# Multi-head attention with coherence weighting and top-two routing over eight experts

A Trainium2 kernel in raw Bass, and a series of changes to it. Each change is traced through the code, then its result is given.

The kernel runs eight batches through attention and then through the experts that are picked for each row. A software-pipelined loop of 16 slots per batch is written once for each engine: Tensor fills score banks, a value bank and two shared `misc` banks, Scalar and Vector empty them, and Pool does in-place updates, fp16 splits and indirect DMAs. `PLAN` places the small products in slots, and `USES` gives each its `misc` side and turn, so that `misc_ready` and `misc_read` can be waited for by count. A tail loop, whose first tiles are started in the last block's slots, then loads row tiles of `TS` = 256 by transposing DMA into two `x_parts` buffers and runs three expert layers on each. All order between engines comes from semaphores that are waited for at explicit counts.

## The inputs

The reference program's inputs, by name, type and shape:

~~~text
x: float32 [8, 512, 256]
cond_256: float32 [8, 64]
L0_cond_Wqkv: float32 [768, 256]
L0_cond_bqkv: float32 [768]
L0_cond_Wout: float32 [256, 256]
L0_cond_bout: float32 [256]
L0_cond_Wc1: float32 [256, 320]
L0_cond_bc1: float32 [256]
L0_cond_Wc2: float32 [16, 256]
L0_cond_bc2: float32 [16]
L0_cond_We1: float32 [256, 64]
L0_cond_be1: float32 [256]
L0_cond_We2: float32 [256, 256]
L0_cond_be2: float32 [256]
L0_cond_ln_g: float32 [256]
L0_cond_ln_b: float32 [256]
L1_cond_rms_w: float32 [256]
L1_cond_wg_W: float32 [256, 8]
L1_cond_wg_b: float32 [8]
L1_cond_gg_W: float32 [64, 8]
L1_cond_gg_b: float32 [8]
L1_cond_W1: float32 [8, 256, 512]
L1_cond_b1: float32 [8, 512]
L1_cond_W2: float32 [8, 512, 512]
L1_cond_b2: float32 [8, 512]
L1_cond_W3: float32 [8, 512, 256]
L1_cond_b3: float32 [8, 256]
~~~

## The kernel

This version passes the check below. Parts that the changes do not touch are left out, as marked.

~~~python
import math
from contextlib import ExitStack
import numpy as np
import concourse.bass as bass
from concourse import mybir
P = 128
B, S, E = 8, 512, 256
H, HD = 16, 16
CD = 64
NX, M = 8, 512
T = B * S
ET = E // P
TT = S // P
G = 4
NG = H // G
HW = 32
SUM = HD
PAIRS = H // 2
Q_PARTS = (0, 0, 1)
K_PARTS = (0, 1, 0)
STACK = HD * len(Q_PARTS)
ROW_HALF = P // 2
SHIFT_UNIT = 32768.0
UNIT_PAIR = float(np.full(2, SHIFT_UNIT, np.float16).view(np.float32)[0])
PSCALE = 8.0
COUPLING = 0.3 * 0.7
KEEP = 1.0 - COUPLING
SCALE = 1.0 / float(HD) ** 0.5
A_RING, B_RING = 3, 2
TS = 256
TILES_MAX = 2 * T // TS + NX - 1
CAP = T + TS
ROW = E + 16
VW = E + HD
CW, DEST = E, E + NX
PADS = (S + TS) // P
WEIGHTS = (ET + M // P) * M + M // P * E
LAYERS = {"w1": (0, M), "w2": (ET * M, M), "w3": ((ET + M // P) * M, E)}
HALF = WEIGHTS // 2
QUARTER = WEIGHTS // 4
WSCALE = 16.0
MT = M // P
SUB = TS // P
SNAPSHOT = B - 3
EARLY = (2 * (SNAPSHOT + 1) * S - NX * (TS - 1)) // TS + 1
UNROLLED = EARLY - 2
AHEAD = 3
# ... lines 48 to 51 left out
ALU = mybir.AluOpType
ACT = mybir.ActivationFunctionType
X = mybir.AxisListType.X
SHAPES = {
# ... lines 56 to 66 left out
PACKS = {
# ... lines 68 to 80 left out
INPUTS = packed()
FIRST_LOADS = ("wq", "wk")
SECOND_LOADS = ("small", "cond")
THIRD_LOADS = ("coh", "pe", "wo", "bv", "bo")
FOURTH_LOADS = ("field", "norm")
SPLIT = ("wq", "wk", "wc1x", "wv")
def program(nc, dram, out):
    with ExitStack() as ctx:
        def sb(name, shape, dt=F32):
            return ctx.enter_context(nc.sbuf_tensor(name, shape, dt))
        banks = [ctx.enter_context(nc.psum_tensor(f"bank{i}", [P, 512], F32)) for i in range(8)]
        xs = nc.dram_tensor("xs", [NX * CAP + TS, ROW], F32).ap()
        parts_dram = nc.dram_tensor("parts_dram", [2, 2 * E, S], F16).ap()
        model(nc, ctx, dram, sb, banks, xs, parts_dram, out)
def shaped(flat, shape):
    names = "abcd"[:len(shape) - 1]
    sizes = dict(zip(names[1:], shape[2:]))
    return flat if len(names) == 1 else flat.rearrange(f"p ({' '.join(names)}) -> p {' '.join(names)}", **sizes)
def carve(flat, at, shape):
    size = int(np.prod(shape[1:]))
    return shaped(flat[0:shape[0], at:at + size], shape)
def after(engine, semaphore, count):
    if not (isinstance(count, int) and count == 0):
        engine.wait_ge(semaphore, count)
SHIFTS_AT = {14: (0, 1), 2: (1, 0), 6: (2, 0), 10: (3, 0)}
PLAN = {
    0: [("coh", 0, 0)],
    1: [("ot", 3, -1), ("v", 0, 1)],
    2: [("at", 1, -1)],
    3: [("op", 0, -1)],
    4: [("op", 1, -1)],
    5: [("ot", 0, 0), ("op", 2, -1)],
    6: [("op", 3, -1)],
    7: [("vs", 0, 0), ("c1", 0, 1)],
    8: [("pj", 0, 2)],
    9: [("ot", 1, 0), ("v", 3, 1)],
    10: [("pj", 2, 2)],
    11: [("at", 0, 0), ("v", 1, 1)],
    12: [("pj", 1, 2), ("count", 0, -1)],
    13: [("ot", 2, 0), ("pj", 3, 2)],
    14: [("v", 2, 1)],
    15: [("c1", 1, 1)],
}
SETUP_PLAN = {-27: ["cond"], -18: ["wog"], -17: ["fp"], 1: ["fpT"], 2: ["gg"], 3: ["field"], 5: ["fa"]}
ROUTE_AT = {(9, 0): 0, (10, 1): 1, (11, 0): 2, (11, 1): 3, (12, 0): 4, (13, 1): 5}
SLOTS = NG * TT
BIAS_AT = {14: 14, 15: 15, 0: 16, 2: 18}
SENT_AT = {8: 0, 10: 1}
LEAD = 6
FIRST, LAST = -28, B * SLOTS
FINAL = (B - 1) * SLOTS
TAIL = {0: [("ot", 3)], 1: [("at", 1)], 2: [("op", 0), ("op", 1)], 3: [("op", 2), ("op", 3)], 7: [("count", 0)]}
TABLE_AT = {(FINAL - 2, 0): 0, (FINAL - 2, 1): 1, (FINAL - 1, 0): 2, (FINAL - 1, 1): 3,
            (FINAL, 0): 4, (FINAL, 1): 5, (FINAL + 1, 0): 6}
RANK_AT = {FINAL + 6 + 2 * n: (1 + n // 2, n % 2) for n in range(2 * AHEAD - 1)}
SPLIT_AT = {FINAL + 4 + n: (n // 4, n % 4) for n in range(4 * AHEAD)}
PROJECTIONS = (0, 2, 1, 3)
PARTS_AT = (10, 12, 14, 15)
WRITES = 16 * 2 * len(PARTS_AT)
def written_before(b):
    return WRITES * b - WRITES // 2 if b > 0 else 0
READS = 16 * 2 * 2 * len(Q_PARTS)
# ... lines 143 to 148 left out
def tasks(s):
    early = [(what, 0, 0) for what in SETUP_PLAN.get(s, [])]
    here = [(what, i, s // SLOTS + ahead) for what, i, ahead in PLAN[s % SLOTS]]
    return early + [t for t in here if 0 <= t[2] < B]
def tail_tasks(i):
    return [(what, n, B - 1) for what, n in TAIL.get(i, [])]
def uses():
    order = [t for s in range(FIRST, LAST) for t in shift_task(s) + tasks(s)]
    order += [t for i in sorted(TAIL) for t in tail_tasks(i)]
    return {t: (n % 2, n // 2) for n, t in enumerate(order)}
USES = uses()
def scored(s):
    return 0 <= s < B * SLOTS
def head_of(n, flip):
    return n ^ 1 if flip else n
def column(h):
    return h % 2 * 2 + h // 2
def model(nc, ctx, dram, sb, banks, xs, parts_dram, out):
    def sem(name):
        return ctx.enter_context(nc.semaphore(name))
    arena = sb("arena", [P, NX, 2, WEIGHTS], F16)
    def room(first, last):
        return arena[:, first:last, :, :].rearrange("p r c n -> p (r c n)")
# ... lines 172 to 254 left out
    NO = TILES_MAX + 2
# ... lines 256 to 262 left out
    def entry(name, i):
        late = not isinstance(i, int) or i >= EARLY
        return tables[late][name][0:1, bass.ds(i, 1)]
# ... lines 266 to 281 left out
    gates_kept = sem("gates_kept")
    squares, logit_link, logits_set, gate_exp = sem("squares"), sem("logit_link"), sem("logits_set"), sem("gate_exp")
    best_set, hot_set, row_link, picked_set = sem("best_set"), sem("hot_set"), sem("row_link"), sem("picked_set")
    v_set, vhalf_set, vpart_set = sem("v_set"), sem("vhalf_set"), sem("vpart_set")
    marked, placed, scattered = sem("marked"), sem("placed"), sem("scattered")
    slot_set = sem("slot_set")
    rows_kept, ends_set, filled = sem("rows_kept"), sem("ends_set"), sem("filled")
    link = sem("link")
    raw_in = [sem("raw_half0"), sem("raw_half1")]
    tile_in, tile_read = [sem(f"tile_in{i}") for i in range(2)], sem("tile_read")
    sent_high, sent_low = sem("sent_high"), sem("sent_low")
    made = [sem(f"layer{i}") for i in range(3)]
    full_set = [sem(f"full{i}") for i in range(2)]
    hi = [sem(f"hi{i}") for i in range(2)]
    lo = [sem(f"lo{i}") for i in range(2)]
    y_made, y_done, y_out = sem("y_made"), sem("y_done"), [sem("y_out0"), sem("y_out1")]
    tag_in = [sem(f"tag_in{i}") for i in range(2)]
    b3_in = sem("b3_in")
    split_hi, split_lo = sem("split_hi"), sem("split_lo")
    early_set, late_set = sem("early_set"), sem("late_set")
# ... lines 302 to 305 left out
    def turns(engine, body):
        for i in range(UNROLLED):
            body(i, i % 2, i // 2 + 1)
        engine.wait_ge(late_set, 1)
        with engine.Fori(0, (TILES_MAX - UNROLLED) // 2) as pair:
            body(2 * pair + UNROLLED, 1, pair + UNROLLED // 2 + 1)
            body(2 * pair + UNROLLED + 1, 0, pair + UNROLLED // 2 + 2)
    def raw_quarter(c):
        return raw[:, c // 2, c % 2 * QUARTER:(c % 2 + 1) * QUARTER]
    def split_rank(i):
        return i + AHEAD if isinstance(i, int) and i + AHEAD < NX else None
    def lows_before(rank, half):
        return 4 * (rank - 1) + 2 * half + 2
    def evicted(engine, t):
        side, no = USES[t]
        engine.wait_ge(misc_read[side], no + 1)
    @block.sync
    def _(sp):
        def load(names, done):
            for n in names:
                sp.dma_start(w[n][tuple(slice(None) for _ in w[n].shape)], dram[n]).then_inc(done, 16)
        def load_x(b):
            sp.dma_start(xT[:, :, :], dram["xT"][:, :, b * S:(b + 1) * S]).then_inc(x_in, 16)
# ... lines 329 to 347 left out
        def read_stack(b, j, pairs, done):
            for half in range(2):
                r = slice(half * ROW_HALF + j * HD, half * ROW_HALF + (j + 1) * HD)
                for stack, c, first in ((q, Q_PARTS[j], 0), (k, K_PARTS[j], E)):
                    here = parts_dram[c][first:first + E, :].rearrange("(i two d) n -> two d i n", two=2, d=HD)
                    sp.dma_start(stack[r, b % 2, pairs, :], here[half][:, pairs, :]).then_inc(done, 16)
        def store_shift(g, b):
            evicted(sp, ("mt", g, b))
# ... lines 356 to 359 left out
        def keep_rows(b):
            evicted(sp, ("op", 3, b))
            sp.dma_start(out[b * S:(b + 1) * S, :].rearrange("(t p) e -> p t e", p=P), rows[:, :, 0:E])\
                .then_inc(rows_kept, 16)
        def load_rank(rank, half):
            if rank > 0:
                sp.wait_ge(split_lo, lows_before(rank, half))
            e = sp.value_load(order[0:1, rank:rank + 1], min_val=0, max_val=NX - 1)
            here = dram["we"][:, bass.ds(e, 1), half * HALF:(half + 1) * HALF].rearrange("p a n -> p (a n)")
            sp.dma_start(raw[:, half, :], here).then_inc(raw_in[half], 16)
        def load_tile(i, par):
            row = sp.value_load(entry("row", i), min_val=0, max_val=NX * CAP)
            sp.dma_start(x_parts[1 - par][:, :, :, :].rearrange("p c e n -> p (c e) n"),
                         xs.bitcast(F16)[bass.ds(row, TS), 0:2 * E], transpose=True).then_inc(tile_in[par], 16)
        def load_tag(i, par):
            row = sp.value_load(entry("row", i), min_val=0, max_val=NX * CAP)
            sp.dma_start(tag[:, par, :, :], xs[bass.ds(row, TS), E:ROW].rearrange("(s p) n -> p s n", p=P)).then_inc(tag_in[par], 16)
        def fill(end):
            sp.dma_start(xs[bass.ds(end, S + TS), :].rearrange("(p r) n -> p r n", r=PADS), dram["pads"])\
                .then_inc(filled, 16)
        load(FIRST_LOADS[0:1], first_in)
        load_x(0)
        load(FIRST_LOADS[1:2], first_in)
# ... lines 383 to 386 left out
        for s in range(FIRST, LAST):
# ... lines 388 to 404 left out
            if s == -1:
                sp.dma_start(xs[NX * CAP:NX * CAP + TS, :].rearrange("(p r) n -> p r n", r=TS // P),
                             dram["pads"][:, 0:TS // P, :]).then_inc(filled, 16)
            if s == FINAL + 2:
                sp.wait_ge(early_set, 1)
# ... lines 410 to 417 left out
                load_tag(0, 0)
            if s == FINAL + 13:
                sp.wait_ge(xr_ready, TT * B)
                sp.wait_ge(fv_set, B)
                sp.wait_ge(coh_set, B)
                load_tile(1, 1)
        load_rank(AHEAD, 1)
        def body(i, par, nth):
            now, r = i if isinstance(i, int) else None, split_rank(i)
            sp.wait_ge(tile_read, i + 2)
            load_tile(i + 2, par)
            if now != 0:
                after(sp, y_done, i - 1)
                load_tag(i, par)
            if r is not None and r + 1 < NX:
                load_rank(r + 1, 0)
            if now == 0:
                evicted(sp, ("ot", 3, B - 1))
                sp.wait_ge(fv_set, B)
                sp.wait_ge(v_set, TT * B)
                sp.wait_ge(shift_in, 32 * B * NG)
                sp.dma_start(b3[:, :, :], dram["b3"]).then_inc(b3_in, 16)
            if r is not None and r + 1 < NX:
                load_rank(r + 1, 1)
            if now == 5:
                keep_rows(B - 1)
            if now is not None and 4 <= now < 8:
                sp.wait_ge(ends_set, 1)
                for e in range(2 * (i - 4), 2 * (i - 3)):
                    fill(sp.value_load(iend[0:1, e:e + 1], min_val=0, max_val=NX * CAP - S - TS))
            if now == UNROLLED - 1:
                sp.wait_ge(scattered, 16 * 2 * TT * B)
        turns(sp, body)
        for par in range(2):
            sp.wait_ge(tag_in[par], 16 * ((TILES_MAX + 1 - par) // 2))
            sp.wait_ge(tile_in[par], 16 * ((TILES_MAX + 3 - par) // 2))
        sp.wait_ge(rows_kept, 16 * B)
        sp.wait_ge(filled, 16 * (NX + 1))
    @block.gpsimd
    def _(pool):
        def split_x(b):
            pool.wait_ge(x_hi, b + 1)
            nc.gpsimd.tensor_tensor(x_low[:, b % 2, :, :], xT[:, :, :], x_high[:, b % 2, :, :], ALU.subtract)\
                .then_inc(x_lo, 1)
        def split_projection(i, b):
# ... lines 463 to 470 left out
        def fade(i, b):
            evicted(pool, ("ot", 2 * i + 1, b))
            c = slice(i * E // 2, (i + 1) * E // 2)
            pool.wait_ge(fv_set, b + 1)
            nc.gpsimd.tensor_tensor(att[:, :, c], att[:, :, c], fv[:, :, c], ALU.add).then_inc(faded, 1)
# ... lines 476 to 481 left out
        def bias_values(i, b):
            evicted(pool, ("v", i, b))
            pool.wait_ge(boc_set, 3)
            if i == 0 and b == 0:
                pool.wait_ge(third_in, 16 * len(THIRD_LOADS))
            here = v[:, b % 2, i, :, 0:HD]
            nc.gpsimd.tensor_tensor(here, here, bvx[:, :].rearrange("p (h d) -> p h d", d=HD), ALU.add).then_inc(v_set, 1)
# ... lines 489 to 509 left out
        def lower_logits(b):
            pool.wait_ge(best_set, b + 1)
            nc.gpsimd.tensor_tensor(logit[:, :, :], logit[:, :, :], best_logit[:, :, None].to_broadcast([P, TT, NX]),
                                    ALU.subtract).then_inc(logits_set, 1)
        def mark(b):
            pool.wait_ge(hot_set, b + 1)
            nc.gpsimd.tensor_tensor(both[:, :, :], hot[:, 0, :, :], hot[:, 1, :, :], ALU.add).then_inc(marked, 1)
# ... lines 517 to 533 left out
        def add_out_bias(i):
            nc.gpsimd.tensor_tensor(xr[:, i, 0:E], xr[:, i, 0:E], w["bo"][:, :], ALU.add).then_inc(xr_ready, 1)
        def targets(b):
# ... lines 537 to 539 left out
            pool.wait_ge(row_link, 2 * b + 2)
            pool.wait_ge(sent_low, 2 * (b + 1))
        def scatter(first, last):
            for n in range(first, last):
                i, t = divmod(n, TT)
                pool.indirect_dma_start(out=xs, out_offset=bass.IndirectOffsetOnAxis(ap=slot[:, i, t:t + 1], axis=0),
                                        in_=sent[:, t, :], in_offset=None).then_inc(scattered, 16)
        def take_hidden(which, i, par, nth=None):
            for m in range(MT):
                pool.wait_ge(hi[which], i * MT + m + 1)
                nc.gpsimd.tensor_tensor(hl[which][:, par, m, :], hf[which][:, m, :], hh[which][:, par, m, :],
                                        ALU.subtract).then_inc(lo[which], 1)
                if which == 1 and m == MT - 2 and not (isinstance(i, int) and i == 0):
                    pool.wait_ge(y_done, i)
                    after(pool, y_out[par], (nth - 1) * 16 * SUB)
        def scatter_result(par):
            for s in range(SUB):
                pool.indirect_dma_start(out=out, out_offset=bass.IndirectOffsetOnAxis(ap=y_dest[:, par, s:s + 1], axis=0),
                                        in_=y[:, par, s, :], in_offset=None, compute_op=ALU.add).then_inc(y_out[par], 16)
# ... lines 559 to 564 left out
        nc.gpsimd.memset(bvx[:, E + NX:VW], 0.0).then_inc(cleared, 1)
        nc.gpsimd.memset(high["wv"][:, :, E + NX:VW], 0.0).then_inc(cleared, 1)
        nc.gpsimd.memset(low["wv"][:, :, E + NX:VW], 0.0).then_inc(cleared, 1)
        pool.wait_ge(second_in, 16 * len(SECOND_LOADS))
        nc.gpsimd.tensor_copy(ident[:, :], w["ident"][:, :]).then_inc(cleared, 1)
        nc.gpsimd.tensor_scalar(region[:, :], w["count"][:, 0:NX], float(CAP), None, ALU.mult).then_inc(cleared, 1)
        nc.gpsimd.tensor_copy(tri16[:, :], w["tri"][:, :]).then_inc(cleared, 1)
        for s in range(FIRST, LAST):
            b, at = s // SLOTS, s % SLOTS
            if at == 2:
                if 0 <= b - 1 < B:
                    fade(1, b - 1)
                if 0 <= b < B:
                    evicted(pool, ("coh", 0, b))
                    nc.gpsimd.tensor_scalar(z[:, :, :], z[:, :, :], -88.0, None, ALU.max).then_inc(z_ready, 1)
            if at == 4 and 0 <= b < B:
                pool.wait_ge(ez_ready, b + 1)
                nc.gpsimd.tensor_scalar(coh[:, b % 2, :, :], ez[:, :, :], 1e-8 / KEEP, (1.0 + 1e-8) / KEEP,
                                        ALU.mult, ALU.add).then_inc(coh_set, 1)
            for t in tasks(s - 1):
                if t[0] == "v":
                    bias_values(t[1], t[2])
            if at == 5 and 0 < b + 2 < B:
                split_x(b + 2)
            if at == 6 and 0 <= b < B:
                sum_values(b)
            if at == 8:
                if 0 <= b - 1 < B:
# ... lines 593 to 621 left out
        take_hidden(0, 0, 0)
        def body(i, par, nth):
            now = i if isinstance(i, int) else None
            take_hidden(0, i + 1, 1 - par)
            if now == 1:
                fade(1, B - 1)
            elif now == 5:
                lower_logits(B - 1)
            take_hidden(1, i, par, nth)
            if now == 1:
                pool.wait_ge(rows_kept, 16 * (SNAPSHOT + 1))
            elif now == UNROLLED - 1:
                pool.wait_ge(rows_kept, 16 * B)
            if now != 0:
                scatter_result(1 - par)
            if now == 4:
                scale_logits(B - 1)
            elif now == 6:
                mark(B - 1)
            elif now == 7:
                weigh_rows(B - 1)
            elif now == 8:
                targets(B - 1)
                pool.wait_ge(filled, 16 * (NX + 1))
                scatter(0, 2)
            elif now == 9:
                scatter(2, 4)
            elif now == 10:
                scatter(4, 6)
            elif now == 11:
                scatter(6, 8)
        turns(pool, body)
        pool.wait_ge(y_done, TILES_MAX)
        pool.wait_ge(y_out[TILES_MAX % 2], 16 * SUB * (TILES_MAX // 2))
        scatter_result((TILES_MAX - 1) % 2)
        for par in range(2):
            pool.wait_ge(y_out[par], 16 * SUB * ((TILES_MAX + 1 - par) // 2))
        pool.wait_ge(scattered, 16 * 2 * TT * B)
    @block.tensor
    def _(pe):
        def a_tile(s, n):
# ... lines 663 to 671 left out
            nc.tensor.matmul(a_bank[no % A_RING][:, :], q[r, par, h // 2, at * P:(at + 1) * P], k[r, par, h // 2, :],
                             start=True, stop=True).then_inc(a_ready, 1)
        def b_tile(s, n):
            h = s // TT % NG * G + n
# ... lines 676 to 681 left out
            nc.tensor.matmul(b_bank[no % B_RING][:, :], k[r, par, h // 2, at * P:(at + 1) * P], q[r, par, h // 2, :],
                             start=True, stop=True).then_inc(b_ready, 1)
        def pv(s):
            g, jt, par = s // TT % NG, s % TT, s // SLOTS % 2
            pe.wait_ge(b_read, (s + 1) * G)
            if jt == 0:
                after(pe, out_copied, s // TT)
            if s % SLOTS == 0:
                pe.wait_ge(cleared, 11)
                pe.wait_ge(bank_cleared, 1)
                pe.wait_ge(v_set, TT * (s // SLOTS + 1))
            for h in range(G):
                last = nc.tensor.matmul(pv_bank[HW * h:HW * h + SUM + 1, :], v[:, par, jt, g * G + h, :], pr[:, jt, h, :],
                                        start=(jt == 0), stop=(jt == TT - 1), tile_position=(0, HW * h))
            last.then_inc(slots_free, 1)
# ... lines 697 to 822 left out
                nc.tensor.matmul(m[:, 0:TT * NX], tri16[:, :], marks, start=True, stop=True, skip_group_check=True)
                for t2 in range(1, TT + 1):
                    last = nc.tensor.matmul(m[:, t2 * NX:(TT + 1) * NX], ones16[:, :], marks[:, 0:(TT + 1 - t2) * NX],
                                            start=False, stop=(t2 == TT), skip_group_check=True)
            last.then_inc(misc_ready[side], 1)
        def weights(name, part, e, k, cols):
            first, width = LAYERS[name]
            at = first + k * width + cols.start
            return arena[:, bass.ds(e, 1), part, at:at + cols.stop - cols.start].rearrange("p a n -> p (a n)")
        def hidden(which, i, par, e, nth=None):
            name, K = ("w1", ET) if which == 0 else ("w2", MT)
            if which == 0:
                pe.wait_ge(tile_in[par], nth * 16)
                xh, xl = (x_parts[1 - par][:, c, :, :] for c in range(2))
                if isinstance(i, int) and i == 0:
                    pe.wait_ge(split_lo, 4)
            for m in range(MT):
                if m % 2 == 0 and not (isinstance(i, int) and i == 0):
                    pe.wait_ge(full_set[which], (i - 1) * MT + m + 2)
                out = layer[which][m // 2][:, m % 2 * TS:(m % 2 + 1) * TS]
                c = slice(m * P, (m + 1) * P)
                for k in range(K):
                    if which == 1 and m == 0:
                        pe.wait_ge(lo[0], i * MT + k + 1)
                    ah, al = (xh[:, k, :], xl[:, k, :]) if which == 0 else (hh[0][:, par, k, :], hl[0][:, par, k, :])
                    for n, (a, part) in enumerate(((ah, 0), (ah, 1), (al, 0))):
                        last = nc.tensor.matmul(out, weights(name, part, e, k, c), a,
                                                start=(k == 0 and n == 0),
                                                stop=(k == K - 1 and n == 2), skip_group_check=True)
                        if which == 0 and m == 0 and k == 0 and n == 0:
                            last.then_inc(tile_read, 1)
                last.then_inc(made[which], 1)
        def final(i, par, e):
            after(pe, y_made, i)
            for s in range(SUB):
                r = slice(s * P, (s + 1) * P)
                for k in range(MT):
                    if s == 0:
                        pe.wait_ge(lo[1], i * MT + k + 1)
                    ah, al = hh[1][:, par, k, r], hl[1][:, par, k, r]
                    for n, (a, part) in enumerate(((ah, 0), (ah, 1), (al, 0))):
                        last = nc.tensor.matmul(y_bank[:, s * E:(s + 1) * E], a,
                                                weights("w3", part, e, k, slice(0, E)),
                                                start=(k == 0 and n == 0),
                                                stop=(k == MT - 1 and n == 2), skip_group_check=True)
            last.then_inc(made[2], 1)
        def rank_of(i):
            return pe.value_load(entry("rank", i), min_val=0, max_val=NX - 1)
        def scores(s, ns):
# ... lines 872 to 876 left out
        for s in range(FIRST, LAST):
            scores(s, (0, 1))
            if scored(s - 1):
                pv(s - 1)
            for t in shift_task(s):
                product(t)
            scores(s, (2, 3))
            for t in tasks(s):
                product(t)
            if s == FINAL + 14:
                pe.wait_ge(a_read, B * SLOTS * G)
                hidden(0, 0, 0, rank_of(0), 1)
        pv(LAST - 1)
        def body(i, par, nth):
            now = i if isinstance(i, int) else None
            next_rank = rank_of(i + 1)
            if now is not None and i + 1 < NX:
                pe.wait_ge(split_lo, 4 * (i + 2))
            hidden(0, i + 1, 1 - par, next_rank, nth + par)
            if now in (0, 3):
                for t in tail_tasks(now):
                    product(t)
            hidden(1, i, par, rank_of(i))
            if now == 1:
                pe.wait_ge(out_copied, B * NG)
            if now != 0:
                final(i - 1, 1 - par, rank_of(i - 1))
            if now in (1, 2, 7):
                for t in tail_tasks(now):
                    product(t)
# ... lines 907 to 909 left out
    def _(act):
        def ready(t):
            side, no = USES[t]
            act.wait_ge(misc_ready[side], no + 1)
            return misc[side], misc_read[side]
        def split_weights(n):
            act.wait_ge(*((first_in, 16 * len(FIRST_LOADS)) if n in FIRST_LOADS else (third_in, 16 * len(THIRD_LOADS))))
            nc.scalar.activation(high[n][:, :, 0:E], w[n][:, :, :], ACT.Copy, scale=PSCALE).then_inc(w_high, 1)
        def split_x(b):
            act.wait_ge(x_in, 16 * (b + 1))
            if b >= 2:
                side, no = USES["c1", 1, b - 2]
                act.wait_ge(misc_ready[side], no + 1)
            nc.scalar.activation(x_high[:, b % 2, :, :], xT[:, :, :], ACT.Copy).then_inc(x_hi, 1)
        def take(t):
            what, i, b = t
            if what == "pj":
                m, done = ready(t)
                if b == 0:
                    act.wait_ge(second_in, 16 * len(SECOND_LOADS))
                after(act, parts_done, 4 * b)
                nc.scalar.activation(full[:, i, :], m[:, :], ACT.Identity, scale=1.0 / PSCALE,
                                     bias=w["bq" if i < ET else "bk"][:, i % ET:i % ET + 1]).then_inc(done, 1)
            elif what == "c1":
                m, done = ready(t)
                nc.scalar.activation(hT[:, i, :], m[:, :], ACT.Tanh, scale=1.0 / PSCALE,
                                     bias=cbias[:, i, b:b + 1]).then_inc(done, 1)
            elif what == "v":
                m, done = ready(t)
                if b >= 2:
                    act.wait_ge(vhalf_set, b - 1)
                    act.wait_ge(gates_kept, b - 1)
                nc.scalar.activation(v[:, b % 2, i, :, 0:HD], m[:, 0:VW].rearrange("p (h d) -> p h d", d=HD), ACT.Copy,
                                     scale=1.0 / PSCALE).then_inc(done, 1)
            elif what == "at":
                m, done = ready(t)
                nc.scalar.activation(attT[:, i, :], m[:, :], ACT.Copy).then_inc(done, 1)
            elif what == "cond":
                m, done = ready(t)
                for f in range(ET):
                    nc.scalar.activation(e1[:, f, :], m[:, f * B:(f + 1) * B], ACT.Relu, bias=w["be1"][:, f:f + 1])
                for f in range(ET):
                    last = nc.scalar.activation(cbias[:, f, :], m[:, (ET + f) * B:(ET + f + 1) * B], ACT.Identity,
                                                bias=w["bc1"][:, f:f + 1])
                last.then_inc(done, 1)
            elif what == "field":
                m, done = ready(t)
                act.wait_ge(max_set, 1)
                nc.scalar.activation(lg[:, :], m[0:B, :], ACT.Exp, bias=st[:, 5:6], accum_out=st[:, 6:7]).then_inc(done, 1)
        def copy_out(s):
            act.wait_ge(slots_free, s + 1)
            if s // TT > 0:
                step = s // TT - 1
                side, no = USES["ot", step % NG, step // NG]
                act.wait_ge(misc_ready[side], no + 1)
            nc.scalar.activation(oT[:, :], pv_bank[:, :], ACT.Copy).then_inc(out_copied, 1)
        def exps(s, ns):
            for n in ns:
                no = s * G + n
                if n == 0:
                    after(act, slots_free, max(s - TT + 1, 0))
                act.wait_ge(b_ready, no + 1)
                nc.scalar.activation(pr[:, s % TT, n, :], b_bank[no % B_RING][:, :], ACT.Exp, scale=SCALE).then_inc(b_read, 1)
        def square_rows(t, b):
            evicted(act, ("op", t, b))
            nc.scalar.activation(squared[t], rows[:, t, 0:E], ACT.Square, accum_out=ssq[:, t:t + 1]).then_inc(squares, 1)
        def weigh(b):
            act.wait_ge(logits_set, 2 * b + 2)
            nc.scalar.activation(gate[:, :, :], logit[:, :, :], ACT.Exp).then_inc(gate_exp, 1)
        def split_quarter(rank, c):
            act.wait_ge(raw_in[c // 2], 16 * (rank + 1))
            if (rank, c) == (0, 0):
                act.wait_ge(parts_out, written_before(B))
                act.wait_ge(x_lo, B)
            elif (rank, c) == (7, 0):
                act.wait_ge(faded, 2 * B)
                evicted(act, ("op", 3, B - 1))
            nc.scalar.activation(arena[:, rank, 0, c * QUARTER:(c + 1) * QUARTER], raw_quarter(c), ACT.Copy, scale=WSCALE)\
                .then_inc(split_hi, 1)
        def send_high(half, b):
            r = slice(half * TT // 2, (half + 1) * TT // 2)
            evicted(act, ("op", r.stop - 1, b))
            after(act, scattered, 16 * 2 * TT * b)
            nc.scalar.activation(sent_parts[:, r, 0, :], rows[:, r, 0:E], ACT.Copy).then_inc(sent_high, 1)
        def take_hidden(which, i, par, splits=None):
            e = act.value_load(entry("expert", i), min_val=0, max_val=NX - 1)
            for m in range(MT):
                act.wait_ge(made[which], i * MT + m // 2 * 2 + 2)
                if not (isinstance(i, int) and i < 1):
                    act.wait_ge(lo[which], (i - 1) * MT + m + 1)
                nc.scalar.activation(hf[which][:, m, :], layer[which][m // 2][:, m % 2 * TS:(m % 2 + 1) * TS],
                                     ACT.Relu, bias=bias[which][:, bass.ds(e, 1), m], scale=1.0 / WSCALE)\
                    .then_inc(full_set[which], 1)
                if splits is not None and m % 2 == 1:
                    split_quarter(splits, m // 2 + 2 * which)
        def load(names, done):
            for n in names:
                act.dma_start(w[n][tuple(slice(None) for _ in w[n].shape)], dram[n]).then_inc(done, 16)
        load(SECOND_LOADS, second_in)
        split_x(0)
# ... lines 1010 to 1012 left out
        for s in range(FIRST, LAST):
            b, at = s // SLOTS, s % SLOTS
            if s == -18:
                split_weights("wc1x")
                split_weights("wv")
            if scored(s):
                exps(s, (0, 1))
            if at % TT == 0 and scored(s - 1):
                copy_out(s - 1)
            if 4 <= at < 8 and 0 <= b - 1 < B:
                square_rows(at - 4, b - 1)
            if at in (8, 9) and 0 <= b - 1 < B:
                send_high(at - 8, b - 1)
            elif at == 10 and 0 <= b - 1 < B:
                weigh(b - 1)
            if scored(s):
                exps(s, (2, 3))
            for t in tasks(s):
                take(t)
            if at == 3 and 0 <= b < B:
                act.wait_ge(z_ready, b + 1)
                nc.scalar.activation(ez[:, :, :], z[:, :, :], ACT.Exp, scale=-1.0).then_inc(ez_ready, 1)
            if at == 4 and 0 < b + 2 < B:
                split_x(b + 2)
            if s == FINAL + 15:
                take_hidden(0, 0, 0)
            if s in SPLIT_AT:
                split_quarter(*SPLIT_AT[s])
        copy_out(LAST - 1)
        def body(i, par, nth):
            r, now = split_rank(i), i if isinstance(i, int) else None
            take_hidden(0, i + 1, 1 - par, r)
            if now == 2:
                take(("at", 1, B - 1))
            if now == 4:
                for t in range(TT):
                    square_rows(t, B - 1)
            elif now == 5:
                send_high(0, B - 1)
                send_high(1, B - 1)
            elif now == 6:
                weigh(B - 1)
            take_hidden(1, i, par, r)
        turns(act, body)
    @block.vector
    def _(dve):
        V = nc.vector
        n_link = [0]
        def chain(ins):
            n_link[0] += 1
            ins.then_inc(link, 1)
            dve.wait_ge(link, n_link[0])
        def reduce_head(s, n):
            no, g = s * G + n, s // TT
            dve.wait_ge(a_ready, no + 1)
            c = column(head_of(n, True))
            V.tensor_reduce(mx[:, g % 2, s % TT, c:c + 1], a_bank[no % A_RING][:, :], X, ALU.max).then_inc(a_read, 1)
        def split_maxima(g):
            dve.wait_ge(a_read, (g + 1) * TT * G)
            V.tensor_scalar(mxp[:, g % 2, :, :], mx[:, g % 2, :, :], -1.0 / SHIFT_UNIT, None, ALU.mult).then_inc(mx_split, 1)
# ... lines 1073 to 1076 left out
        def first_guess(r, t, m):
            chain(V.tensor_scalar(t.bitcast(I32), m.bitcast(I32), 1, None, ALU.arith_shift_right))
            chain(V.tensor_scalar(r.bitcast(I32), t.bitcast(I32), -1.0, float(0x5f3759df), ALU.mult, ALU.add))
        def take(t):
# ... lines 1081 to 1113 left out
            elif what == "field":
                V.tensor_reduce(st[:, 5:6], m[0:B, :], X, ALU.max, negate=True).then_inc(max_set, 1)
                dve.wait_ge(done, no + 1)
                chain(V.reciprocal(st[:, 7:8], st[:, 6:7]))
# ... lines 1118 to 1127 left out
            elif what == "mt":
                if b * NG + i >= 2:
                    dve.wait_ge(shift_in, 32 * (b * NG + i - 1))
                V.tensor_copy(shift[:, i % 2, :], m[0:G, 0:S // 2].bitcast(F16)).then_inc(done, 1)
            elif what == "op":
                dve.wait_ge(gates_kept, b + 1)
                dve.wait_ge(xr_ready, TT * b + i + 1)
                after(dve, rows_kept, 16 * b)
                V.tensor_tensor(rows[:, i, 0:E + NX], m[:, 0:E + NX], xr[:, i, :], ALU.add).then_inc(done, 1)
            elif what == "count":
                chain(V.tensor_tensor(row[:, :, :], start[:, None, :].to_broadcast([P, TT, NX]),
# ... lines 1139 to 1143 left out
            elif what == "ot":
                dve.wait_ge(coh_set, b + 1)
                o = m[:, :].rearrange("p (t h r) -> p t h r", t=TT, h=G)
                chain(V.tensor_tensor(div[:, :, :], o[:, :, :, SUM], coh[:, b % 2, :, i * G:(i + 1) * G], ALU.mult))
# ... lines 1148 to 1151 left out
        def over_experts(a):
            return a[:, :, None].to_broadcast([P, TT, NX])
        def numbers():
            return w["count"][:, None, 0:NX].to_broadcast([P, TT, NX])
# ... lines 1156 to 1182 left out
        def running(sums, a):
            chain(V.tensor_tensor(square[:, :, :], w["upto"][:, :, :], a[:, None, :].to_broadcast([P, NX, NX]), ALU.mult))
            chain(V.reduce_sum(sums, square[:, :, :], axis=X))
# ... lines 1186 to 1233 left out
        def late_table(step):
# ... lines 1235 to 1255 left out
            elif step == 4:
                look_up(number[:, :], moved, n, 2 * NX)
                chain(V.tensor_scalar(used[:, :], w["count"][:, :], ends[:, 2 * NX - 1:2 * NX], None, ALU.is_lt))
                chain(V.scalar_tensor_tensor(number[:, :], w["count"][:, :], float(TS), number[:, :], ALU.mult, ALU.subtract))
                chain(V.scalar_tensor_tensor(number[:, :], number[:, :], float(-NX * CAP), used[:, :], ALU.add, ALU.mult))
                V.tensor_scalar(tables[1]["row"][:, :], number[:, :], float(NX * CAP), None, ALU.add).then_inc(late_set, 1)
        def split_weights(n):
            dve.wait_ge(w_high, SPLIT.index(n) + 1)
            V.scalar_tensor_tensor(low[n][:, :, 0:E], w[n][:, :, :], PSCALE, high[n][:, :, 0:E], ALU.mult, ALU.subtract)\
                .then_inc(w_low, 1)
        def send_low(half, b):
            r = slice(half * TT // 2, (half + 1) * TT // 2)
            dve.wait_ge(sent_high, 2 * b + half + 1)
            V.tensor_tensor(sent_parts[:, r, 1, :], rows[:, r, 0:E], sent_parts[:, r, 0, :], ALU.subtract).then_inc(sent_low, 1)
        def take_hidden(which, i, par, splits=None):
            for m in range(MT):
                dve.wait_ge(full_set[which], i * MT + m + 1)
                if m == 0 and not (isinstance(i, int) and i < 2):
                    dve.wait_ge(made[which + 1], (i - 1) * (MT if which == 0 else 1))
                nc.vector.tensor_copy(hh[which][:, par, m, :], hf[which][:, m, :]).then_inc(hi[which], 1)
                if splits is not None and m % 2 == 1:
                    split_quarter(splits, m // 2 + 2 * which)
        def take_final(i, par, nth):
            e = dve.value_load(entry("expert", i), min_val=0, max_val=NX - 1)
            dve.wait_ge(made[2], i + 1)
            after(dve, y_out[par], (nth - 1) * 16 * SUB)
            for s in range(SUB):
# ... lines 1283 to 1285 left out
            last.then_inc(y_made, 1)
            dve.wait_ge(tag_in[par], 16 * nth)
            dve.wait_ge(y_made, i + 1)
            for s in range(SUB):
                nc.vector.tensor_scalar(y[:, par, s, :], y[:, par, s, :], tag[:, par, s, bass.ds(e, 1)], None, ALU.mult)
            nc.vector.tensor_copy(y_dest[:, par, :], tag[:, par, :, DEST - E]).then_inc(y_done, 1)
        def split_quarter(rank, c):
# ... lines 1293 to 1308 left out
            V.scalar_tensor_tensor(lo_part, raw_quarter(c), WSCALE, hi_part, ALU.mult, ALU.subtract).then_inc(split_lo, 1)
        def set_units(half):
            r = slice(half * ROW_HALF + HW, (half + 1) * ROW_HALF)
            V.memset(k[r, :, :, :].bitcast(F32), UNIT_PAIR).then_inc(ones_set, 1)
# ... lines 1313 to 1331 left out
        for s in range(FIRST, LAST):
# ... lines 1333 to 1360 left out
            if s in SPLIT_AT:
                split_quarter(*SPLIT_AT[s])
        def body(i, par, nth):
            r, now = split_rank(i), i if isinstance(i, int) else None
            if now == 3:
                take(("op", 0, B - 1))
                take(("op", 1, B - 1))
            take_hidden(0, i + 1, 1 - par, r)
            if now == 5:
                route_batch(0, B - 1)
            elif now == 6:
                route_batch(1, B - 1)
                route_batch(2, B - 1)
            elif now == 8:
                route_batch(5, B - 1)
                late_table(0)
            elif now == 9:
                late_table(2)
            elif now == 10:
                late_table(4)
            take_hidden(1, i, par, r)
            if now == 1:
                dve.wait_ge(b3_in, 16)
            if now == 0:
                take(("ot", 3, B - 1))
            else:
                take_final(i - 1, 1 - par, nth if par else nth - 1)
            if now == 3:
                take(("op", 2, B - 1))
                take(("op", 3, B - 1))
            elif now == 6:
                route_batch(3, B - 1)
                route_batch(4, B - 1)
            elif now == 5:
                send_low(0, B - 1)
                send_low(1, B - 1)
            elif now == 7:
                take(("count", 0, B - 1))
            elif now == 8:
                late_table(1)
            elif now == 9:
                late_table(3)
        turns(dve, body)
        take_final(TILES_MAX - 1, (TILES_MAX - 1) % 2, (TILES_MAX - 1) // 2 + 1)
def kernel(**inputs):
# ... lines 1406 to 1410 left out
    for n, shape in INPUTS.items():
        assert list(arrays[n].shape) == shape, n
        dram[n] = nc.dram_tensor("in_" + n, shape, F32, kind="ExternalInput").ap()
    out = nc.dram_tensor("out", OUT, F32, kind="ExternalOutput").ap()
# ... lines 1415 to 1423 left out
    def cols(a):
        return np.asarray(a).reshape(-1, P).T
    def rows(a):
        a = np.asarray(a)
        return a.reshape(-1, P, a.shape[-1]).transpose(1, 0, 2)
    def rep(a, n=P):
        return np.broadcast_to(np.asarray(a), (n, np.asarray(a).shape[-1]))
    def by_rows(a):
        a = np.asarray(a)
        return a.reshape(NX, -1, P, a.shape[-1]).transpose(2, 0, 1, 3).reshape(P, NX, -1)
# ... lines 1434 to 1464 left out
OUT = [T + TS, E]
def finish(out):
    return np.asarray(out)[:T].reshape(B, S, E)
~~~

## The check

Each version is built for the chip and then run in the instruction-level simulator with its race detector on. The run must end, and the outputs must be finite and agree with the reference within bounds. A version can fail by a data race (a PSUM bank conflict among them), a semaphore race, a deadlock, NaN or inf, wrong values, a read of memory that it has not written, or a refusal by the build. The simulator fills memory that was never written with NaN and refuses most reads of bytes that still belong to an earlier tile.

## Change 1, to the kernel above

~~~diff
--- before.py
+++ after.py
@@ -106,8 +106,8 @@
 PLAN = {
     0: [("coh", 0, 0)],
     1: [("ot", 3, -1), ("v", 0, 1)],
-    2: [("at", 1, -1)],
-    3: [("op", 0, -1)],
+    2: [("at", 1, -1), ("v", 1, 1)],
+    3: [("v", 2, 1), ("op", 0, -1)],
     4: [("op", 1, -1)],
     5: [("ot", 0, 0), ("op", 2, -1)],
     6: [("op", 3, -1)],
~~~

The change adds `("v", 1, 1)` and `("v", 2, 1)` to slots 2 and 3 of `PLAN` and keeps their entries at slots 11 and 14. Two things are to be checked: whether `USES` gives every executed task the `misc` side and count of its own turn, and whether `bias_values` adds `bvx` and raises `v_set` once per part, `TT` times per batch.

`uses()` builds `{t: (n % 2, n // 2) for n, t in enumerate(order)}`, so a repeated task keeps its last `n`. For batch 0, `cond`, four `pj`, `wog`, `fp` and `v` 0 take n = 0 to 7. The first `("v", 1, 0)`, at s = -14, is n = 8: side 0, turn 4. After `v` 2, `c1` 0, `pj` 0, `v` 3 and `pj` 2, the second, at s = -5, is n = 14: side 0, turn 7. Both occurrences look up turn 7.

So at s = -14 Scalar's `ready(t)` waits for `misc_ready[0]` at 8. Side 0 was filled for `cond`, `pj` 2, `pj` 3 and `fp`; this product makes five at most. `misc[0]` is one bank, and only the waiting take would empty that product, so three more fills cannot follow.

On Pool, `bias_values(1, 0)` at s = -13 waits for `misc_read[0]` at 8, which needs the parked take, and `split_x(1)` at s = -11 stays behind it. Six `v_set` increments per batch against `TT` = 4 are a second fault, but no `pv` is reached. The engines deadlock.

Verdict: it deadlocks.

Result: the version deadlocked.

~~~text
DeadlockException: Deadlock detected!
simulate(): machine quiescent with 33 timeline(s) still parked — deadlock:
  core 0 I-104: parked on SemWait { wait: SyncWait { sync_type: semaphore, id: 119, ant_name: Some("x_lo"), wait_mode: sem_ge_imm, wait_value: Some(2), wait_reg: None }, receive_overhead_ns: 0 }
  core 0 I-1505: parked on SemWait { wait: SyncWait { sync_type: semaphore, id: 136, ant_name: Some("read0"), wait_mode: sem_ge_imm, wait_value: Some(8), wait_reg: None }, receive_overhead_ns: 8 }
  core 0 I-15947: parked on SemWait { wait: SyncWait { sync_type: semaphore, id: 134, ant_name: Some("ready0"), wait_mode: sem_ge_imm, wait_value: Some(8), wait_reg: None }, receive_overhead_ns: 8 }
[cut]
~~~

## Change 2, to the kernel above

~~~diff
--- before.py
+++ after.py
@@ -115,10 +115,10 @@
     8: [("pj", 0, 2)],
     9: [("ot", 1, 0), ("v", 3, 1)],
     10: [("pj", 2, 2)],
-    11: [("at", 0, 0), ("v", 1, 1)],
+    11: [("at", 0, 0)],
     12: [("pj", 1, 2), ("count", 0, -1)],
     13: [("ot", 2, 0), ("pj", 3, 2)],
-    14: [("v", 2, 1)],
+    14: [],
     15: [("c1", 1, 1)],
 }
 SETUP_PLAN = {-27: ["cond"], -18: ["wog"], -17: ["fp"], 1: ["fpT"], 2: ["gg"], 3: ["field"], 5: ["fa"]}
~~~

The change removes the `("v", 1, 1)` and `("v", 2, 1)` tasks from slots 11 and 14 of `PLAN` and puts them nowhere else. Two things are to be checked: whether `v_set` still reaches the `TT * (s // SLOTS + 1)` that `pv` waits for, and whether parts 1 and 2 of `v[:, b % 2]` are written for each batch before `pv` reads them.

Pool calls `bias_values` for each `v` task of `tasks(s - 1)`, and each call raises `v_set` by 1. `PLAN` now names only `("v", 0, 1)` and `("v", 3, 1)`, so batch 0 leaves `v_set` at 2. Tensor issues `pv(0)` at s = 1, and since `s % SLOTS == 0` there, it waits for `TT * (0 + 1)` = 4.

The next increment belongs to `("v", 0, 1)`, a task of s = 1. Tensor's loop runs `pv(s - 1)` before `for t in tasks(s)`, so that product is queued behind the wait. Pool's `bias_values(0, 1)` waits for the eviction of the same product, and Scalar's take waits for its `misc_ready`. Scalar is itself held in `exps(1, (2, 3))` for `b_ready` at 7, while `scores(1, (2, 3))` also stands behind `pv(0)`. `v_set` stays at 2 and the circle is closed.

Parts 1 and 2 of `v` have lost both printed writers of columns `0:HD`, Scalar's take and `bias_values`. They would be read by `pv(1)` and `pv(2)`, which come after the blocked `pv(0)`, so the count is met first: a deadlock.

Verdict: it deadlocks.

Result: the version deadlocked.

~~~text
DeadlockException: Deadlock detected!
simulate(): machine quiescent with 51 timeline(s) still parked — deadlock:
  core 0 I-130: parked on SemWait { wait: SyncWait { sync_type: semaphore, id: 137, ant_name: Some("read1"), wait_mode: sem_ge_imm, wait_value: Some(10), wait_reg: None }, receive_overhead_ns: 0 }
  core 0 I-1536: parked on SemWait { wait: SyncWait { sync_type: semaphore, id: 136, ant_name: Some("read0"), wait_mode: sem_ge_imm, wait_value: Some(10), wait_reg: None }, receive_overhead_ns: 8 }
  core 0 I-15531: parked on SemWait { wait: SyncWait { sync_type: semaphore, id: 128, ant_name: Some("b_ready"), wait_mode: sem_ge_imm, wait_value: Some(7), wait_reg: None }, receive_overhead_ns: 8 }
[cut]
~~~

## Change 3, to the kernel above

This one passes the check and is taken as given; later changes start from it.

~~~diff
--- before.py
+++ after.py
@@ -106,8 +106,8 @@
 PLAN = {
     0: [("coh", 0, 0)],
     1: [("ot", 3, -1), ("v", 0, 1)],
-    2: [("at", 1, -1)],
-    3: [("op", 0, -1)],
+    2: [("at", 1, -1), ("v", 1, 1)],
+    3: [("v", 2, 1), ("op", 0, -1)],
     4: [("op", 1, -1)],
     5: [("ot", 0, 0), ("op", 2, -1)],
     6: [("op", 3, -1)],
@@ -115,16 +115,16 @@
     8: [("pj", 0, 2)],
     9: [("ot", 1, 0), ("v", 3, 1)],
     10: [("pj", 2, 2)],
-    11: [("at", 0, 0), ("v", 1, 1)],
+    11: [("at", 0, 0)],
     12: [("pj", 1, 2), ("count", 0, -1)],
     13: [("ot", 2, 0), ("pj", 3, 2)],
-    14: [("v", 2, 1)],
+    14: [],
     15: [("c1", 1, 1)],
 }
 SETUP_PLAN = {-27: ["cond"], -18: ["wog"], -17: ["fp"], 1: ["fpT"], 2: ["gg"], 3: ["field"], 5: ["fa"]}
 ROUTE_AT = {(9, 0): 0, (10, 1): 1, (11, 0): 2, (11, 1): 3, (12, 0): 4, (13, 1): 5}
 SLOTS = NG * TT
-BIAS_AT = {14: 14, 15: 15, 0: 16, 2: 18}
+BIAS_AT = {14: 14, 15: 15, 0: 16, 1: 17}
 SENT_AT = {8: 0, 10: 1}
 LEAD = 6
 FIRST, LAST = -28, B * SLOTS
@@ -571,16 +571,16 @@
         nc.gpsimd.tensor_copy(tri16[:, :], w["tri"][:, :]).then_inc(cleared, 1)
         for s in range(FIRST, LAST):
             b, at = s // SLOTS, s % SLOTS
+            if at == 1 and 0 <= b < B:
+                evicted(pool, ("coh", 0, b))
+                nc.gpsimd.tensor_scalar(z[:, :, :], z[:, :, :], -88.0, None, ALU.max).then_inc(z_ready, 1)
             if at == 2:
                 if 0 <= b - 1 < B:
                     fade(1, b - 1)
                 if 0 <= b < B:
-                    evicted(pool, ("coh", 0, b))
-                    nc.gpsimd.tensor_scalar(z[:, :, :], z[:, :, :], -88.0, None, ALU.max).then_inc(z_ready, 1)
-            if at == 4 and 0 <= b < B:
-                pool.wait_ge(ez_ready, b + 1)
-                nc.gpsimd.tensor_scalar(coh[:, b % 2, :, :], ez[:, :, :], 1e-8 / KEEP, (1.0 + 1e-8) / KEEP,
-                                        ALU.mult, ALU.add).then_inc(coh_set, 1)
+                    pool.wait_ge(ez_ready, b + 1)
+                    nc.gpsimd.tensor_scalar(coh[:, b % 2, :, :], ez[:, :, :], 1e-8 / KEEP, (1.0 + 1e-8) / KEEP,
+                                            ALU.mult, ALU.add).then_inc(coh_set, 1)
             for t in tasks(s - 1):
                 if t[0] == "v":
                     bias_values(t[1], t[2])
@@ -986,11 +986,10 @@
                 evicted(act, ("op", 3, B - 1))
             nc.scalar.activation(arena[:, rank, 0, c * QUARTER:(c + 1) * QUARTER], raw_quarter(c), ACT.Copy, scale=WSCALE)\
                 .then_inc(split_hi, 1)
-        def send_high(half, b):
-            r = slice(half * TT // 2, (half + 1) * TT // 2)
-            evicted(act, ("op", r.stop - 1, b))
+        def send_high(b):
+            evicted(act, ("op", TT - 1, b))
             after(act, scattered, 16 * 2 * TT * b)
-            nc.scalar.activation(sent_parts[:, r, 0, :], rows[:, r, 0:E], ACT.Copy).then_inc(sent_high, 1)
+            nc.scalar.activation(sent_parts[:, :, 0, :], rows[:, :, 0:E], ACT.Copy).then_inc(sent_high, 1)
         def take_hidden(which, i, par, splits=None):
             e = act.value_load(entry("expert", i), min_val=0, max_val=NX - 1)
             for m in range(MT):
@@ -1021,8 +1020,8 @@
                 copy_out(s - 1)
             if 4 <= at < 8 and 0 <= b - 1 < B:
                 square_rows(at - 4, b - 1)
-            if at in (8, 9) and 0 <= b - 1 < B:
-                send_high(at - 8, b - 1)
+            if at == 8 and 0 <= b - 1 < B:
+                send_high(b - 1)
             elif at == 10 and 0 <= b - 1 < B:
                 weigh(b - 1)
             if scored(s):
@@ -1048,8 +1047,7 @@
                 for t in range(TT):
                     square_rows(t, B - 1)
             elif now == 5:
-                send_high(0, B - 1)
-                send_high(1, B - 1)
+                send_high(B - 1)
             elif now == 6:
                 weigh(B - 1)
             take_hidden(1, i, par, r)
@@ -1265,7 +1263,7 @@
                 .then_inc(w_low, 1)
         def send_low(half, b):
             r = slice(half * TT // 2, (half + 1) * TT // 2)
-            dve.wait_ge(sent_high, 2 * b + half + 1)
+            dve.wait_ge(sent_high, b + 1)
             V.tensor_tensor(sent_parts[:, r, 1, :], rows[:, r, 0:E], sent_parts[:, r, 0, :], ALU.subtract).then_inc(sent_low, 1)
         def take_hidden(which, i, par, splits=None):
             for m in range(MT):
~~~

## Change 4, on top of change 3

~~~diff
--- before.py
+++ after.py
@@ -288,8 +288,7 @@
     rows_kept, ends_set, filled = sem("rows_kept"), sem("ends_set"), sem("filled")
     link = sem("link")
     raw_in = [sem("raw_half0"), sem("raw_half1")]
-    tile_in, tile_read = [sem(f"tile_in{i}") for i in range(2)], sem("tile_read")
-    sent_high, sent_low = sem("sent_high"), sem("sent_low")
+    tile_in, sent_high, sent_low = sem("tile_in"), sem("sent_high"), sem("sent_low")
     made = [sem(f"layer{i}") for i in range(3)]
     full_set = [sem(f"full{i}") for i in range(2)]
     hi = [sem(f"hi{i}") for i in range(2)]
@@ -370,7 +369,7 @@
         def load_tile(i, par):
             row = sp.value_load(entry("row", i), min_val=0, max_val=NX * CAP)
             sp.dma_start(x_parts[1 - par][:, :, :, :].rearrange("p c e n -> p (c e) n"),
-                         xs.bitcast(F16)[bass.ds(row, TS), 0:2 * E], transpose=True).then_inc(tile_in[par], 16)
+                         xs.bitcast(F16)[bass.ds(row, TS), 0:2 * E], transpose=True).then_inc(tile_in, 16)
         def load_tag(i, par):
             row = sp.value_load(entry("row", i), min_val=0, max_val=NX * CAP)
             sp.dma_start(tag[:, par, :, :], xs[bass.ds(row, TS), E:ROW].rearrange("(s p) n -> p s n", p=P)).then_inc(tag_in[par], 16)
@@ -424,7 +423,7 @@
         load_rank(AHEAD, 1)
         def body(i, par, nth):
             now, r = i if isinstance(i, int) else None, split_rank(i)
-            sp.wait_ge(tile_read, i + 2)
+            sp.wait_ge(made[0], (i + 1) * MT)
             load_tile(i + 2, par)
             if now != 0:
                 after(sp, y_done, i - 1)
@@ -450,7 +449,7 @@
         turns(sp, body)
         for par in range(2):
             sp.wait_ge(tag_in[par], 16 * ((TILES_MAX + 1 - par) // 2))
-            sp.wait_ge(tile_in[par], 16 * ((TILES_MAX + 3 - par) // 2))
+        sp.wait_ge(tile_in, 16 * (TILES_MAX + 2))
         sp.wait_ge(rows_kept, 16 * B)
         sp.wait_ge(filled, 16 * (NX + 1))
     @block.gpsimd
@@ -829,10 +828,10 @@
             first, width = LAYERS[name]
             at = first + k * width + cols.start
             return arena[:, bass.ds(e, 1), part, at:at + cols.stop - cols.start].rearrange("p a n -> p (a n)")
-        def hidden(which, i, par, e, nth=None):
+        def hidden(which, i, par, e):
             name, K = ("w1", ET) if which == 0 else ("w2", MT)
             if which == 0:
-                pe.wait_ge(tile_in[par], nth * 16)
+                pe.wait_ge(tile_in, (i + 1) * 16)
                 xh, xl = (x_parts[1 - par][:, c, :, :] for c in range(2))
                 if isinstance(i, int) and i == 0:
                     pe.wait_ge(split_lo, 4)
@@ -849,8 +848,6 @@
                         last = nc.tensor.matmul(out, weights(name, part, e, k, c), a,
                                                 start=(k == 0 and n == 0),
                                                 stop=(k == K - 1 and n == 2), skip_group_check=True)
-                        if which == 0 and m == 0 and k == 0 and n == 0:
-                            last.then_inc(tile_read, 1)
                 last.then_inc(made[which], 1)
         def final(i, par, e):
             after(pe, y_made, i)
@@ -885,14 +882,14 @@
                 product(t)
             if s == FINAL + 14:
                 pe.wait_ge(a_read, B * SLOTS * G)
-                hidden(0, 0, 0, rank_of(0), 1)
+                hidden(0, 0, 0, rank_of(0))
         pv(LAST - 1)
         def body(i, par, nth):
             now = i if isinstance(i, int) else None
             next_rank = rank_of(i + 1)
             if now is not None and i + 1 < NX:
                 pe.wait_ge(split_lo, 4 * (i + 2))
-            hidden(0, i + 1, 1 - par, next_rank, nth + par)
+            hidden(0, i + 1, 1 - par, next_rank)
             if now in (0, 3):
                 for t in tail_tasks(now):
                     product(t)
@@ -1028,7 +1025,7 @@
                 exps(s, (2, 3))
             for t in tasks(s):
                 take(t)
-            if at == 3 and 0 <= b < B:
+            if at == 1 and 0 <= b < B:
                 act.wait_ge(z_ready, b + 1)
                 nc.scalar.activation(ez[:, :, :], z[:, :, :], ACT.Exp, scale=-1.0).then_inc(ez_ready, 1)
             if at == 4 and 0 < b + 2 < B:
~~~

The change replaces the two `tile_in` semaphores with one, gates `load_tile` on `made[0]` instead of `tile_read`, and moves the `ez` activation to slot 1. Two things are to be checked: whether `tile_in` at `(i + 1) * 16` proves that tile `i` itself has landed when another `load_tile` is in flight, and whether the slot-1 `z_ready` wait is met without later Scalar work.

Every `load_tile` now adds 16 to one `tile_in`, and `hidden` for tile `i` waits for `(i + 1) * 16`. Tile 1 is loaded at `FINAL + 13`. In `body(0)` the sync engine waits for `made[0]` at `MT` = 4, which `hidden(0, 0, ...)` supplies, and issues `load_tile(2, 0)`. Tensor's wait for 32, in `hidden(0, 1, ...)`, comes after those four increments, and nothing makes the third load wait for it.

So the loads of tiles 1 and 2 can be in flight together while Tensor waits for 32. The Trainium skill's page "DMA: Bandwidth & Descriptors" says that a DMA's engines raise its semaphore separately, and that a later DMA's early completions can fill an earlier one's count. With 16 from tile 0, 10 from tile 1 and 6 from tile 2 the wait passes, and matmuls read `x_parts[0]` before tile 1 has landed. The count 32 does not identify tile 1.

The `z_ready` wait at slot 1 holds: Pool's clamp of batch `b` is at its own slot 1, before its `ez_ready` wait, and needs only the eviction of `coh`, a slot-0 task that Scalar does not take. The fault is the semaphore race on `tile_in`.

Verdict: it fails with a semaphore race.

Result: the version failed with a semaphore race.

~~~text
SemaphoreRace: SP (I-663) increments semaphore 166:tile_in from 32 to 48 and is not ordered after PE (I-7473)'s wait for it >= 32, which can be met by SP (I-616) (incremented it to 32) and also by this update: on hardware the wait may pass after either.
~~~

## Change 5, on top of change 3

~~~diff
--- before.py
+++ after.py
@@ -424,7 +424,7 @@
         load_rank(AHEAD, 1)
         def body(i, par, nth):
             now, r = i if isinstance(i, int) else None, split_rank(i)
-            sp.wait_ge(tile_read, i + 2)
+            sp.wait_ge(made[0], (i + 1) * MT)
             load_tile(i + 2, par)
             if now != 0:
                 after(sp, y_done, i - 1)
@@ -1028,7 +1028,7 @@
                 exps(s, (2, 3))
             for t in tasks(s):
                 take(t)
-            if at == 3 and 0 <= b < B:
+            if at == 1 and 0 <= b < B:
                 act.wait_ge(z_ready, b + 1)
                 nc.scalar.activation(ez[:, :, :], z[:, :, :], ACT.Exp, scale=-1.0).then_inc(ez_ready, 1)
             if at == 4 and 0 < b + 2 < B:
~~~

The change makes the sync engine wait for `made[0]` instead of `tile_read` before `load_tile(i + 2, par)`, and moves the `ez` activation from slot 3 to slot 1. Two things are to be checked: whether `made[0]` at `(i + 1) * MT` proves that all reads of `x_parts[1 - par]` for tile `i` are finished, and whether the slot-1 `z_ready` wait is met without later Scalar work.

`hidden(0, i, par, ...)` reads `x_parts[1 - par]` in 24 matmuls, six for each of `MT` = 4 values of `m`, and the last of each six raises `made[0]`. The count `(i + 1) * MT` is reached by the last matmul of tile `i`. The Trainium skill's page "TensorE: Matmul & The Clock Gate" states that matmuls start and complete in program order, so every read of tile `i` has finished by then. `load_tile(i + 2, par)` writes that same `x_parts[1 - par]`, while tile `i + 1` uses the other buffer.

The load also raises `tile_in[par]`. Tensor passed its wait for tile `i` on that semaphore before the matmuls that raise `made[0]`, and tile `i + 1` is counted on the other semaphore, so the new increment cannot satisfy an older wait. `tile_read` is still raised, with no printed waiter left.

Pool's clamp at slot 1 waits only for the eviction of `("coh", 0, b)`, filled at slot 0 and not taken by Scalar. It raises `z_ready` once per batch and precedes Pool's slot-2 `ez_ready` wait, which Scalar's slot 1 then supplies. Scalar's later takes at slots 2 and 3 are not needed for it.

Verdict: it passes the check.

Result: the version passed the check.
